# Ordering of the masked-row scratch in the one-hot embedding lookup for fields 3, 11 and 19 of an attention-FM kernel

A Trainium2 kernel in raw Bass, reviewed for correctness before it was run.

## The reference

~~~python
import numpy as np
import jax
import jax.numpy as jnp
def _softmax(x, axis=-1):
    return jax.nn.softmax(x, axis=axis)
def _gelu(x):
    return jax.nn.gelu(x, approximate=True)
def _silu(x):
    return jax.nn.silu(x)
def _sigmoid(x):
    return jax.nn.sigmoid(x)
def _layernorm(x, axis=-1, eps=1e-05):
    m = jnp.mean(x, axis=axis, keepdims=True)
    v = jnp.var(x, axis=axis, keepdims=True)
    return (x - m) / jnp.sqrt(v + eps)
def _scatter_add(tgt, idx, src, axis=0):
    return tgt.at[idx].add(src)
def _segment_sum(src, seg, n):
    return jax.ops.segment_sum(src, seg, n)
kernel_name = 'mk_rec_standalone_d1_rec_r8_469b24'
def setup_inputs(seed: int=0):
    np.random.seed(seed)
    _w = jnp.asarray
    def _rec_inputs():
        import jax
        import jax.numpy as jnp
        _rk = jax.random.key(seed)
        r_dense = -0.00338568 + 1.0005 * jax.random.normal(jax.random.fold_in(_rk, 1), (2048, 13), jnp.float32)
        r_sparse = jnp.stack([jax.random.randint(jax.random.fold_in(jax.random.fold_in(_rk, 2), 0), (2048,), 2, 12500, jnp.int32), jax.random.randint(jax.random.fold_in(jax.random.fold_in(_rk, 2), 1), (2048,), 1, 99999, jnp.int32), jax.random.randint(jax.random.fold_in(jax.random.fold_in(_rk, 2), 2), (2048,), 0, 12500, jnp.int32), jax.random.randint(jax.random.fold_in(jax.random.fold_in(_rk, 2), 3), (2048,), 5, 12500, jnp.int32), jax.random.randint(jax.random.fold_in(jax.random.fold_in(_rk, 2), 4), (2048,), 20, 99993, jnp.int32), jax.random.randint(jax.random.fold_in(jax.random.fold_in(_rk, 2), 5), (2048,), 0, 99993, jnp.int32), jax.random.randint(jax.random.fold_in(jax.random.fold_in(_rk, 2), 6), (2048,), 2, 99999, jnp.int32), jax.random.randint(jax.random.fold_in(jax.random.fold_in(_rk, 2), 7), (2048,), 2, 99995, jnp.int32), jax.random.randint(jax.random.fold_in(jax.random.fold_in(_rk, 2), 8), (2048,), 0, 99999, jnp.int32), jax.random.randint(jax.random.fold_in(jax.random.fold_in(_rk, 2), 9), (2048,), 2, 99986, jnp.int32), jax.random.randint(jax.random.fold_in(jax.random.fold_in(_rk, 2), 10), (2048,), 4, 99999, jnp.int32), jax.random.randint(jax.random.fold_in(jax.random.fold_in(_rk, 2), 11), (2048,), 15, 99999, jnp.int32), jax.random.randint(jax.random.fold_in(jax.random.fold_in(_rk, 2), 12), (2048,), 0, 99989, jnp.int32), jax.random.randint(jax.random.fold_in(jax.random.fold_in(_rk, 2), 13), (2048,), 5, 99990, jnp.int32), jax.random.randint(jax.random.fold_in(jax.random.fold_in(_rk, 2), 14), (2048,), 2, 99996, jnp.int32), jax.random.randint(jax.random.fold_in(jax.random.fold_in(_rk, 2), 15), (2048,), 3, 99994, jnp.int32), jax.random.randint(jax.random.fold_in(jax.random.fold_in(_rk, 2), 16), (2048,), 0, 99998, jnp.int32), jax.random.randint(jax.random.fold_in(jax.random.fold_in(_rk, 2), 17), (2048,), 13, 99998, jnp.int32), jax.random.randint(jax.random.fold_in(jax.random.fold_in(_rk, 2), 18), (2048,), 10, 12498, jnp.int32), jax.random.randint(jax.random.fold_in(jax.random.fold_in(_rk, 2), 19), (2048,), 0, 99999, jnp.int32), jax.random.randint(jax.random.fold_in(jax.random.fold_in(_rk, 2), 20), (2048,), 0, 99995, jnp.int32), jax.random.randint(jax.random.fold_in(jax.random.fold_in(_rk, 2), 21), (2048,), 1, 99998, jnp.int32), jax.random.randint(jax.random.fold_in(jax.random.fold_in(_rk, 2), 22), (2048,), 1, 99997, jnp.int32), jax.random.randint(jax.random.fold_in(jax.random.fold_in(_rk, 2), 23), (2048,), 2, 99989, jnp.int32), jax.random.randint(jax.random.fold_in(jax.random.fold_in(_rk, 2), 24), (2048,), 6, 12500, jnp.int32), jax.random.randint(jax.random.fold_in(jax.random.fold_in(_rk, 2), 25), (2048,), 2, 99995, jnp.int32)], axis=1)
        return (r_dense, r_sparse)
    r_dense, r_sparse = _rec_inputs()
    def _L0_rec_setup():
        import jax, jax.numpy as jnp
        import numpy as np
        B, N_DENSE, N_FIELDS, VOCAB, EMBED_DIM, ATT_DIM = (2048, 13, 26, 12500, 32, 8)
        FIRST, SECOND = np.triu_indices(N_FIELDS, k=1)
        key = jax.random.key(seed)
        ks = jax.random.split(key, 8)
        dense = jax.random.normal(ks[0], (B, N_DENSE), dtype=jnp.float32)
        sparse = jax.random.randint(ks[1], (B, N_FIELDS), 0, VOCAB, dtype=jnp.int32)
        s = 1.0 / np.sqrt(EMBED_DIM)
        embed_tables = jax.random.normal(ks[2], (N_FIELDS, VOCAB, EMBED_DIM), dtype=jnp.float32) * 0.01
        att_w_w = jax.random.normal(ks[3], (EMBED_DIM, ATT_DIM), dtype=jnp.float32) * s
        att_w_b = jnp.zeros((ATT_DIM,), dtype=jnp.float32)
        att_d_w = jax.random.normal(ks[4], (ATT_DIM, 1), dtype=jnp.float32) * (1.0 / np.sqrt(ATT_DIM))
        att_d_b = jnp.zeros((1,), dtype=jnp.float32)
        fin_w = jax.random.normal(ks[5], (EMBED_DIM + N_DENSE, 1), dtype=jnp.float32) * 0.05
        fin_b = jnp.zeros((1,), dtype=jnp.float32)
        return {'dense': dense, 'sparse': sparse, 'embed_tables': embed_tables, 'att_w_w': att_w_w, 'att_w_b': att_w_b, 'att_d_w': att_d_w, 'att_d_b': att_d_b, 'fin_w': fin_w, 'fin_b': fin_b}
    _L0_rec_all = _L0_rec_setup()
    _L0_rec_in = {k: v for k, v in _L0_rec_all.items() if k in ('embed_tables', 'att_w_w', 'att_w_b', 'att_d_w', 'att_d_b', 'fin_w', 'fin_b')}
    del _L0_rec_all
    return {'r_dense': r_dense, 'r_sparse': r_sparse, 'L0_rec_embed_tables': _L0_rec_in['embed_tables'], 'L0_rec_att_w_w': _L0_rec_in['att_w_w'], 'L0_rec_att_w_b': _L0_rec_in['att_w_b'], 'L0_rec_att_d_w': _L0_rec_in['att_d_w'], 'L0_rec_att_d_b': _L0_rec_in['att_d_b'], 'L0_rec_fin_w': _L0_rec_in['fin_w'], 'L0_rec_fin_b': _L0_rec_in['fin_b']}
def reference(r_dense, r_sparse, L0_rec_embed_tables, L0_rec_att_w_w, L0_rec_att_w_b, L0_rec_att_d_w, L0_rec_att_d_b, L0_rec_fin_w, L0_rec_fin_b):
    import jax
    import jax.numpy as jnp
    def _L0_rec_ref(dense, sparse, embed_tables, att_w_w, att_w_b, att_d_w, att_d_b, fin_w, fin_b):
        import jax, jax.numpy as jnp
        import numpy as np
        B, N_DENSE, N_FIELDS, VOCAB, EMBED_DIM, ATT_DIM = (2048, 13, 26, 12500, 32, 8)
        FIRST, SECOND = np.triu_indices(N_FIELDS, k=1)
        emb = jax.vmap(lambda tbl, idx: tbl[idx], in_axes=(0, 1), out_axes=1)(embed_tables, sparse)
        bi = emb[:, FIRST, :] * emb[:, SECOND, :]
        a = jax.nn.relu(jnp.einsum('bpd,dh->bph', bi, att_w_w) + att_w_b)
        scores = jnp.einsum('bph,ho->bpo', a, att_d_w) + att_d_b
        att_weight = jax.nn.softmax(scores, axis=1)
        att_out = jnp.sum(att_weight * bi, axis=1)
        x = jnp.concatenate([att_out, dense], axis=-1)
        out = jax.nn.sigmoid(x @ fin_w + fin_b)
        return out.reshape(out.shape[0])
    y = _L0_rec_ref(r_dense, r_sparse, L0_rec_embed_tables, L0_rec_att_w_w, L0_rec_att_w_b, L0_rec_att_d_w, L0_rec_att_d_b, L0_rec_fin_w, L0_rec_fin_b)
    return y
_drawn_inputs = setup_inputs
def setup_inputs(seed=0):
    import zlib
    import numpy as np
    out = dict(_drawn_inputs(seed))
    spreads = {'L0_rec_att_w_b': (0.0, 2.0)}
    factors = {'L0_rec_embed_tables': 64.0, 'L0_rec_att_d_w': 64.0, 'L0_rec_att_w_w': 8.0}
    for name, (base, spread) in spreads.items():
        noise = np.random.default_rng([zlib.crc32(name.encode()), seed]).standard_normal(out[name].shape)
        drawn = base * np.exp(spread * noise) if base else spread * noise
        out[name] = jnp.asarray(drawn.astype(out[name].dtype))
    for name, factor in factors.items():
        out[name] = (out[name] * factor).astype(out[name].dtype)
    return out
~~~

## The kernel before

This version failed with a data race:

~~~text
RaceCondition: Single-core race (core 0)
WRITE(look_masked) without proper synchronization with prior op READ(look_masked) which is DVE instruction #34, but this WRITE is only synchronized with DVE instructions through #33.
Prior Instruction I-3333 : DVE TensorReduce wait:S[look_masked_done]>=1 out=[dt.float32@emb_set+416:[[3328, 128], [1, 32]]] in=[dt.float32@look_masked_set:[[448, 128], [14, 32], [1, 14]]] op=AluOpType.add axis=AxisListType.X  update:S[look_summed]++1
Current Instruction I-3335 : DVE TensorTensor wait:S[looked]>=4 out=[dt.float32@look_masked_set:[[448, 128], [1, 448]]] in=[dt.float32@looked_rows_set:[[512, 128], [1, 32], [32, 14]], dt.float32@look_mask_set+28:[[672, 128], [0, 32], [1, 14]]] op=AluOpType.mult  update:S[look_masked_done]++1
~~~

~~~python
from contextlib import ExitStack
import concourse.bass as bass
from concourse import mybir
P = 128
G = 4
COL_TILES = 4
PAIRS_C = 4
PAIRS_G = COL_TILES * PAIRS_C
TILE = P // COL_TILES
GROUPS_B = 8
ROWS_G = P // GROUPS_B
PAIRS_B = GROUPS_B * PAIRS_G
RING = 8
HIDDEN = 6
BATCH = 4
LOOK = (3, 11, 19)
LOOK_TILES = (3, 4, 4)
CHUNKS = 7
CHUNK_ROWS = 14
PART_ROWS = CHUNKS * CHUNK_ROWS
STEPS = (slice(0, 4), slice(4, 7))
STEP_FIELDS = (*range(1, 19), 20, 22)
END_STEPS = 2
FIRST_FIELDS = 13
def layout(n_fields, n_dense):
    at, cols = 0, {}
    for name, width in (("offset", n_fields), ("w", TILE), ("fin", GROUPS_B * TILE), ("d", 2 * TILE), ("bias_a", 1),
                        ("bias_s", 1), ("dense_w", n_dense), ("fin_b", 1), ("ident", P),
                        ("look_chunk", CHUNKS), ("look_row", CHUNK_ROWS)):
        cols[name] = slice(at, at + width)
        at += width
    return cols, at
def attention_fm(nc, dense, sparse, tables, params, look_index, chunk_numbers, out):
    f32, i32 = mybir.dt.float32, mybir.dt.int32
    ALU, ACT, AX = mybir.AluOpType, mybir.ActivationFunctionType, mybir.AxisListType
    B, F = sparse.shape
    V, D = tables.shape[1:]
    N_DENSE = dense.shape[1]
    T = B // P
    QUADS = T // G
    PAIRS = F * (F - 1) // 2
    GROUPS = -(-PAIRS // PAIRS_G)
    BANKS = -(-GROUPS // GROUPS_B)
    FULL = BANKS - 1
    LAST = PAIRS - (GROUPS - 1) * PAIRS_G
    LAST_C = -(-LAST // COL_TILES)
    EARLY_PAIRS = FULL * PAIRS_B
    END_GROUPS = GROUPS - FULL * GROUPS_B
    WIDTH = (GROUPS - 1) * PAIRS_G + LAST_C * COL_TILES
    COPIES = F - 1
    LOOKS = len(LOOK)
    assert P * PART_ROWS >= V and P * PART_ROWS - V <= V and LOOK[-1] < F - 1 and CHUNK_ROWS * D <= PAIRS_C * P
    steps = [(q, n, g, part) for q in range(QUADS) for n in range(LOOKS) for g in range(G - LOOK_TILES[n], G)
             for part in range(len(STEPS))]
    TILES_Q = sum(LOOK_TILES)
    STEPS_Q = TILES_Q * len(STEPS)
    AHEAD = LOOK_TILES[0] * len(STEPS)
    assert len(STEP_FIELDS) + END_STEPS == STEPS_Q and END_STEPS == len(STEPS)
    def tiles_through_look(n):
        return sum(LOOK_TILES[:n + 1])
    def first_step(q, n):
        return q * STEPS_Q + (tiles_through_look(n) - LOOK_TILES[n]) * len(STEPS)
    def steps_beside(q, f):
        if f == 0:
            return list(range(AHEAD)) if q == 0 else []
        at = AHEAD + q * STEPS_Q
        if f == F:
            return [i for i in range(at + len(STEP_FIELDS), at + STEPS_Q) if i < len(steps)]
        return [i for i in [at + STEP_FIELDS.index(f)] if i < len(steps)] if f in STEP_FIELDS else []
    def onehots_for(numbers):
        return [(steps[i][0], steps[i][1], steps[i][3]) for i in numbers if steps[i][2] == G - LOOK_TILES[steps[i][1]]]
    def tiles_ended(numbers):
        return [i // len(STEPS) for i in numbers if steps[i][3] == len(STEPS) - 1]
    for q in range(QUADS):
        for f in STEP_FIELDS:
            for i in steps_beside(q, f):
                of, n = steps[i][:2]
                assert f + 1 < LOOK[n] if of == q else of == q + 1 and LOOK[n] < f
    def gathers_of(f):
        if f in LOOK:
            return G - LOOK_TILES[LOOK.index(f)]
        return G
    assert G * D == P and B % (P * G) == 0 and RING < GROUPS and 1 < END_GROUPS
    pieces = []
    for f in range(F):
        a, end = f * (f - 1) // 2, f * (f + 1) // 2
        while a < end:
            b = min(end, (a // PAIRS_G + 1) * PAIRS_G)
            pieces.append((f, a, b))
            a = b
    PIECES = len(pieces)
    def pieces_before_field(f):
        return sum(1 for piece in pieces if piece[0] < f)
    def pieces_through_group(g):
        return sum(1 for piece in pieces if piece[1] < (g + 1) * PAIRS_G)
    def groups_of(f):
        first, end = f * (f - 1) // 2 // PAIRS_G, f * (f + 1) // 2 // PAIRS_G
        return list(range(first, GROUPS if f == F - 1 else end)) if f else []
    batch_ends = [gr for gr in range(GROUPS) if gr == GROUPS - 1 or
                  gr % BATCH == BATCH - 1 and gr < FULL * GROUPS_B or
                  gr == GROUPS - 4]
    assert groups_of(F - 1) == [GROUPS - 3, GROUPS - 2, GROUPS - 1] and groups_of(F - 2) == [GROUPS - 4]
    BATCHES = len(batch_ends)
    def batches_through_group(gr):
        return 1 + sum(1 for end in batch_ends if end < gr)
    def place(gr):
        return gr % BATCH * 2 + gr % GROUPS_B // BATCH
    EARLY_FIELD = 1 + next(f for f in range(F) if FULL * GROUPS_B in groups_of(f))
    assert EARLY_FIELD < F - 1
    def pairs_c(gr):
        return PAIRS_C if gr < GROUPS - 1 else LAST_C
    cols, _ = layout(F, N_DENSE)
    ctx = ExitStack()
    with ctx:
        def sb(name, shape, dt=f32):
            return ctx.enter_context(nc.sbuf_tensor(name, shape, dt))
        def psum(name, shape):
            return ctx.enter_context(nc.psum_tensor(name, shape, f32))
        def sem(name):
            return ctx.enter_context(nc.semaphore(name))
        par = sb("par", [P, params.shape[1]])
        ids = sb("ids", [P, T, F], i32)
        clamped = sb("clamped", [P, T, F])
        wrap = sb("wrap", [P, T, F])
        moved = sb("moved", [P, T, F])
        rows_first = sb("rows_first", [P, G, FIRST_FIELDS], i32)
        rows = sb("rows", [P, T, F], i32)
        emb = sb("emb", [P, F, G * D])
        look_table = sb("look_table", [P, LOOKS, CHUNKS, CHUNK_ROWS * D])
        index = sb("index", [QUADS * LOOKS * G, P], i32)
        index_clamped = sb("index_clamped", [QUADS * LOOKS * G, P])
        index_wrap = sb("index_wrap", [QUADS * LOOKS * G, P])
        index_part = sb("index_part", [QUADS * LOOKS * G, P])
        index_chunk = sb("index_chunk", [QUADS * LOOKS * G, P])
        chunk_of = sb("chunk_of", [P, 2, LOOKS, G * P])
        look_id = sb("look_id", [P, LOOKS, T])
        look_part = sb("look_part", [P, LOOKS, T])
        look_chunk = sb("look_chunk", [P, LOOKS, T])
        look_i = sb("look_i", [P, LOOKS, T])
        look_mask = sb("look_mask", [P, LOOKS, T, CHUNK_ROWS])
        onehot = sb("onehot", [P, CHUNKS, G * P])
        look_masked = sb("look_masked", [P, D, CHUNK_ROWS])
        emb_t = sb("emb_t", [P, COPIES, P])
        ring = sb("ring", [P, RING, PAIRS_C, COL_TILES, P])
        hidden = sb("hidden", [P, HIDDEN, PAIRS_C * P])
        second_s = sb("second_s", [P, PAIRS_C * P])
        second_f = sb("second_f", [P, PAIRS_C * P])
        score = sb("score", [P, G, WIDTH])
        final = sb("final", [P, G, WIDTH])
        expd = sb("expd", [P, G, PAIRS])
        weighed = sb("weighed", [P, PAIRS])
        neg_max = sb("neg_max", [P, G])
        neg_max_early = sb("neg_max_early", [P, G])
        neg_max_late = sb("neg_max_late", [P, G])
        rise = sb("rise", [P, G])
        fade = sb("fade", [P, G])
        early = sb("early", [P, 2, G])
        late = sb("late", [P, 2, G])
        faded = sb("faded", [P, 2, G])
        total = sb("total", [P, 2, G])
        inv = sb("inv", [P, G])
        pooled = sb("pooled", [P, T])
        feats = sb("feats", [P, T, N_DENSE])
        feats_w = sb("feats_w", [P, T, N_DENSE])
        linear = sb("linear", [P, T])
        linear_b = sb("linear_b", [P, T])
        logit = sb("logit", [P, T])
        decay = sb("decay", [P, T])
        decay1 = sb("decay1", [P, T])
        prob = sb("prob", [P, T])
        turned = psum("turned", [P, PAIRS_C, P])
        first = [psum(f"first{i}", [P, PAIRS_C * P]) for i in range(2)]
        sums_s = psum("sums_s", [P, PAIRS_C * P])
        sums_f = psum("sums_f", [P, PAIRS_C * P])
        back_s = psum("back_s", [P, PAIRS_C, P])
        back_f = psum("back_f", [P, PAIRS_C, P])
        looked_rows = psum("looked_rows", [P, PAIRS_C * P])[:, 0:CHUNK_ROWS * D]
        chunk_here = turned[:, 2, 0:CHUNKS]
        ids_in = sem("ids_in")
        offsets_in = sem("offsets_in")
        par_in = sem("par_in")
        feats_in = sem("feats_in")
        rows_steps = sem("rows_steps")
        rows_first_ready = sem("rows_first_ready")
        rows_ready = sem("rows_ready")
        gathered = [sem(f"gathered{f}") for f in range(F)]
        transposed = sem("transposed")
        look_table_in = [sem(f"look_table_in{n}") for n in range(len(LOOK))]
        index_in = sem("index_in")
        index_steps = sem("index_steps")
        index_chunk_made = sem("index_chunk_made")
        chunk_numbers_home = sem("chunk_numbers_home")
        chunk_of_in = [sem(f"chunk_of_in{i}") for i in range(2)]
        chunk_here_made = sem("chunk_here_made")
        look_id_steps = sem("look_id_steps")
        look_mask_made = sem("look_mask_made")
        onehot_made = sem("onehot_made")
        looked = sem("looked")
        look_masked_done = sem("look_masked_done")
        look_summed = sem("look_summed")
        pieces_done = sem("pieces_done")
        first_done = sem("first_done")
        relu_done = sem("relu_done")
        scores_done = sem("scores_done")
        finals_done = sem("finals_done")
        second_s_done = sem("second_s_done")
        second_f_done = sem("second_f_done")
        second_f_end_done = sem("second_f_end_done")
        back_s_done = sem("back_s_done")
        back_f_done = sem("back_f_done")
        score_done = sem("score_done")
        score_end_done = sem("score_end_done")
        final_done = sem("final_done")
        early_max_done = sem("early_max_done")
        early_exp_done = sem("early_exp_done")
        early_num_done = sem("early_num_done")
        late_max_done = sem("late_max_done")
        max_done = sem("max_done")
        rise_done = sem("rise_done")
        fade_done = sem("fade_done")
        late_exp_done = sem("late_exp_done")
        late_num_done = sem("late_num_done")
        faded_done = sem("faded_done")
        total_done = sem("total_done")
        inv_done = sem("inv_done")
        pooled_done = sem("pooled_done")
        linear_steps = sem("linear_steps")
        logit_done = sem("logit_done")
        decay_done = sem("decay_done")
        decay1_done = sem("decay1_done")
        prob_done = sem("prob_done")
        stored = sem("stored")
        def scores_in_bank(places):
            return back_s[:].rearrange("p c (e g j) -> p e g c j", g=G, j=COL_TILES)[:, places]
        def finals_in_bank(places):
            return back_f[:].rearrange("p c (j e g) -> p e g c j", e=GROUPS_B, g=G)[:, places]
        every = slice(0, GROUPS_B)
        end_whole = slice(0, GROUPS_B, 2)
        end_last = slice(place(GROUPS - 1), place(GROUPS - 1) + 1)
        assert END_GROUPS == BATCH + 1
        def pairs_of(tile, gr, n):
            cut = tile[:, :, gr * PAIRS_G:(gr + n) * PAIRS_G]
            return cut.rearrange("p g (e c j) -> p e g c j", c=PAIRS_C, j=COL_TILES)
        block = ctx.enter_context(nc.Block())
        @block.sync
        def _(sp):
            sp.dma_start(ids[:], sparse.rearrange("(p t) f -> p t f", t=T)).then_inc(ids_in, 16)
            sp.dma_start(index[:], look_index).then_inc(index_in, 16)
            stacked = tables.rearrange("f v d -> (f v) d")
            def load_table(n):
                rows_n = stacked[LOOK[n] * V:LOOK[n] * V + P * PART_ROWS]
                sp.dma_start(look_table[:, n], rows_n.rearrange("(p c i) d -> p c (i d)", p=P, c=CHUNKS)
                             ).then_inc(look_table_in[n], 16)
            def load_chunks(q):
                if q >= 2:
                    sp.wait_ge(onehot_made, (q - 1) * (LOOKS * len(STEPS)))
                sp.dma_start(chunk_of[:, q % 2].rearrange("p n b -> p (n b)"), chunk_numbers[q:q + 1].broadcast_to(
                    (P, LOOKS * G * P))).then_inc(chunk_of_in[q % 2], 16)
            load_table(0)
            sp.dma_start(feats[:], dense.rearrange("(p t) n -> p t n", t=T)).then_inc(feats_in, 16)
            sp.wait_ge(index_chunk_made, 1)
            sp.dma_start(chunk_numbers.rearrange("q (r p) -> (q r) p", p=P), index_chunk[:]
                         ).then_inc(chunk_numbers_home, 16)
            sp.wait_ge(chunk_numbers_home, 16)
            load_chunks(0)
            sp.wait_ge(chunk_of_in[0], 16)
            load_table(1)
            load_chunks(1)
            sp.wait_ge(transposed, 6)
            load_table(2)
            for q in range(2, QUADS):
                load_chunks(q)
            sp.wait_ge(prob_done, 1)
            sp.dma_start(out.rearrange("(p t) -> p t", t=T), prob[:]).then_inc(stored, 16)
            sp.wait_ge(stored, 16)
        @block.gpsimd
        def _(pool):
            stacked = tables.rearrange("f v d -> (f v) d")
            pool.wait_ge(rows_first_ready, 1)
            for q in range(QUADS):
                for f in range(F):
                    if q == 0 and f == FIRST_FIELDS:
                        pool.wait_ge(rows_ready, 1)
                    if q and gathers_of(f):
                        pool.wait_ge(transposed, (q - 1) * F + f + 1)
                    for g in range(gathers_of(f)):
                        if q == 0 and f < FIRST_FIELDS:
                            row = rows_first[:, g, f:f + 1]
                        else:
                            row = rows[:, q * G + g, f:f + 1]
                        pool.indirect_dma_start(
                            emb[:, f, g * D:(g + 1) * D], None, stacked, bass.IndirectOffsetOnAxis(ap=row, axis=0),
                        ).then_inc(gathered[f], 16)
        @block.tensor
        def _(pe):
            ident = par[:, cols["ident"]]
            w = par[:, cols["w"]]
            fin = par[:, cols["fin"]].rearrange("p (e r) -> p e r", e=GROUPS_B)
            d_sel = par[:, cols["d"]].rearrange("p (e r) -> p e r", e=2)
            pe.wait_ge(par_in, 16)
            for q in range(QUADS):
                def look_up(i):
                    of, n, g, part = steps[i]
                    pe.wait_ge(look_table_in[n], 16)
                    pe.wait_ge(onehot_made, (of * LOOKS + n) * len(STEPS) + part + 1)
                    if part == 0 and i:
                        pe.wait_ge(look_masked_done, i // len(STEPS))
                    for c in range(STEPS[part].start, STEPS[part].stop):
                        mm = nc.tensor.matmul(looked_rows, onehot[:, c, g * P:(g + 1) * P], look_table[:, n, c, :],
                                              start=c == 0, stop=c == CHUNKS - 1)
                    mm.then_inc(looked, 1)
                def beside(f):
                    for i in steps_beside(q, f):
                        look_up(i)
                def first_products(gr):
                    pe.wait_ge(pieces_done, q * PIECES + pieces_through_group(gr))
                    if gr >= 2:
                        pe.wait_ge(relu_done, q * GROUPS + (gr - 1))
                    n = pairs_c(gr)
                    for j in range(COL_TILES):
                        mm = nc.tensor.matmul(first[gr % 2][j * TILE:(j + 1) * TILE, 0:n * P], w,
                                              ring[:, gr % RING, 0:n, j, :], start=True, stop=True)
                    mm.then_inc(first_done, 1)
                def final_products(gr):
                    n, e = gr // GROUPS_B, gr % GROUPS_B
                    if e == 0 and n:
                        pe.wait_ge(second_f_done, q * FULL + n)
                    row = fin[:, place(gr), :]
                    for j in range(COL_TILES):
                        mm = nc.tensor.matmul(sums_f[j * TILE:(j + 1) * TILE, 0:pairs_c(gr) * P], row,
                                              ring[:, gr % RING, 0:pairs_c(gr), j, :], start=e == 0,
                                              stop=e == GROUPS_B - 1 or gr >= GROUPS - 2, skip_group_check=True)
                    mm.then_inc(finals_done, 1)
                def score_products(batch):
                    first_gr, end = batch_ends[batch - 1] + 1 if batch else 0, batch_ends[batch]
                    n = first_gr // GROUPS_B
                    pe.wait_ge(relu_done, q * GROUPS + (end + 1))
                    if first_gr % GROUPS_B == 0 and n:
                        pe.wait_ge(second_s_done, q * BANKS + n)
                    for gr in range(first_gr, end + 1):
                        tile, half = place(gr) // 2, place(gr) % 2
                        cut = slice(0, pairs_c(gr) * P)
                        mm = nc.tensor.matmul(sums_s[tile * TILE:(tile + 1) * TILE, cut], d_sel[:, half, :],
                                              hidden[:, gr % HIDDEN, cut], start=half == 0,
                                              stop=half == 1 or gr >= FULL * GROUPS_B, skip_group_check=True)
                    mm.then_inc(scores_done, 1)
                def finals_back(n):
                    if n < FULL:
                        pe.wait_ge(second_f_done, q * FULL + (n + 1))
                    else:
                        pe.wait_ge(second_f_end_done, q + 1)
                    if n:
                        pe.wait_ge(final_done, q * BANKS + n)
                    for c in range(PAIRS_C):
                        mm = nc.tensor.transpose(back_f[:, c, :], second_f[:, c * P:(c + 1) * P], ident)
                    mm.then_inc(back_f_done, 1)
                def scores_back(n):
                    pe.wait_ge(second_s_done, q * BANKS + (n + 1))
                    if n:
                        pe.wait_ge(score_done, q * FULL + n)
                    for c in range(PAIRS_C):
                        mm = nc.tensor.transpose(back_s[:, c, :], second_s[:, c * P:(c + 1) * P], ident)
                    mm.then_inc(back_s_done, 1)
                end_steps = steps_beside(q, F)
                beside(0)
                for f in range(1, F - 1):
                    done = groups_of(f)
                    for gr in done:
                        if gr == done[-1]:
                            beside(f)
                        first_products(gr)
                        if gr - 1 in batch_ends:
                            score_products(batch_ends.index(gr - 1))
                        final_products(gr)
                        if gr and gr % GROUPS_B == 0:
                            finals_back(gr // GROUPS_B - 1)
                            scores_back(gr // GROUPS_B - 1)
                    if not done:
                        beside(f)
                score_products(BATCHES - 2)
                first_products(GROUPS - 3)
                final_products(GROUPS - 3)
                first_products(GROUPS - 2)
                first_products(GROUPS - 1)
                final_products(GROUPS - 2)
                for i in end_steps[:1]:
                    look_up(i)
                score_products(BATCHES - 1)
                for i in end_steps[1:]:
                    look_up(i)
                final_products(GROUPS - 1)
                scores_back(FULL)
                finals_back(FULL)
        @block.scalar
        def _(act):
            act.dma_start(par[:, cols["offset"]], params[:, cols["offset"]]).then_inc(offsets_in, 16)
            rest = slice(cols["offset"].stop, params.shape[1])
            act.dma_start(par[:, rest], params[:, rest]).then_inc(par_in, 16)
            act.wait_ge(par_in, 16)
            for q in range(QUADS):
                def relu_group(gr):
                    act.wait_ge(first_done, q * GROUPS + (gr + 1))
                    if gr >= HIDDEN:
                        act.wait_ge(scores_done, q * BATCHES + batches_through_group(gr - HIDDEN))
                    cut = slice(0, pairs_c(gr) * P)
                    nc.scalar.activation(hidden[:, gr % HIDDEN, cut], first[gr % 2][:, cut], ACT.Relu,
                                         bias=par[:, cols["bias_a"]]).then_inc(relu_done, 1)
                def copy_finals(n):
                    act.wait_ge(finals_done, q * GROUPS + (n + 1) * GROUPS_B)
                    if n:
                        act.wait_ge(back_f_done, q * BANKS + n)
                    nc.scalar.activation(second_f[:], sums_f[:], ACT.Copy).then_inc(second_f_done, 1)
                def copy_scores(n):
                    act.wait_ge(scores_done, q * BATCHES + batches_through_group(min((n + 1) * GROUPS_B, GROUPS) - 1))
                    if n:
                        act.wait_ge(back_s_done, q * BANKS + n)
                    nc.scalar.activation(second_s[:], sums_s[:], ACT.Identity,
                                         bias=par[:, cols["bias_s"]]).then_inc(second_s_done, 1)
                def finals_home(n):
                    act.wait_ge(back_f_done, q * BANKS + (n + 1))
                    whole = GROUPS_B if n < FULL else END_GROUPS - 1
                    mv = nc.scalar.activation(pairs_of(final, n * GROUPS_B, whole),
                                              finals_in_bank(every if n < FULL else end_whole), ACT.Copy)
                    if n == FULL:
                        end = final[:, :, (GROUPS - 1) * PAIRS_G:].rearrange("p g (c j) -> p g c j", j=COL_TILES)
                        mv = nc.scalar.activation(end, finals_in_bank(end_last)[:, 0, :, 0:LAST_C, :], ACT.Copy)
                    mv.then_inc(final_done, 1)
                def scores_home(n):
                    act.wait_ge(back_s_done, q * BANKS + (n + 1))
                    nc.scalar.activation(pairs_of(score, n * GROUPS_B, GROUPS_B), scores_in_bank(every),
                                         ACT.Copy).then_inc(score_done, 1)
                def exponentiate_early():
                    act.wait_ge(early_max_done, q + 1)
                    for g in range(G):
                        nc.scalar.activation(expd[:, g, 0:EARLY_PAIRS], score[:, g, 0:EARLY_PAIRS], ACT.Exp,
                                             bias=neg_max_early[:, g:g + 1],
                                             accum_out=early[:, 0, g:g + 1]).then_inc(early_exp_done, 1)
                for f in range(1, F):
                    done = groups_of(f)
                    for gr in done:
                        relu_group(gr)
                        if gr == done[-1] and f == EARLY_FIELD:
                            exponentiate_early()
                        if gr % GROUPS_B == GROUPS_B - 1:
                            copy_finals(gr // GROUPS_B)
                        if gr and gr % GROUPS_B == 0:
                            copy_scores(gr // GROUPS_B - 1)
                            finals_home(gr // GROUPS_B - 1)
                            scores_home(gr // GROUPS_B - 1)
                copy_scores(FULL)
                finals_home(FULL)
                act.wait_ge(max_done, q + 1)
                for g in range(G):
                    nc.scalar.activation(expd[:, g, EARLY_PAIRS:], score[:, g, EARLY_PAIRS:PAIRS], ACT.Exp,
                                         bias=neg_max[:, g:g + 1],
                                         accum_out=late[:, 0, g:g + 1]).then_inc(late_exp_done, 1)
                    if g == 1:
                        act.wait_ge(rise_done, q + 1)
                        nc.scalar.activation(fade[:], rise[:], ACT.Exp).then_inc(fade_done, 1)
            act.wait_ge(logit_done, 1)
            nc.scalar.activation(decay[:], logit[:], ACT.Exp, scale=-1.0).then_inc(decay_done, 1)
        @block.vector
        def _(dve):
            dve.wait_ge(ids_in, 16)
            dve.wait_ge(offsets_in, 16)
            def make_rows(made, t, f, to, ready):
                nc.vector.tensor_scalar(clamped[:, 0:t, 0:f], ids[:, 0:t, 0:f], float(-V), float(V - 1),
                                        ALU.max, ALU.min).then_inc(rows_steps, 1)
                dve.wait_ge(rows_steps, made + 1)
                nc.vector.tensor_scalar(wrap[:, 0:t, 0:f], clamped[:, 0:t, 0:f], 0.0, float(V),
                                        ALU.is_lt, ALU.mult).then_inc(rows_steps, 1)
                offset = par[:, cols["offset"]][:, 0:f].unsqueeze(1).broadcast_to((P, t, f))
                nc.vector.tensor_tensor(moved[:, 0:t, 0:f], clamped[:, 0:t, 0:f], offset, ALU.add).then_inc(rows_steps, 1)
                dve.wait_ge(rows_steps, made + 3)
                nc.vector.tensor_tensor(to[:], moved[:, 0:t, 0:f], wrap[:, 0:t, 0:f], ALU.add).then_inc(ready, 1)
            make_rows(0, G, FIRST_FIELDS, rows_first, rows_first_ready)
            dve.wait_ge(index_in, 16)
            nc.vector.tensor_scalar(index_clamped[:], index[:], float(-V), float(V - 1), ALU.max, ALU.min
                                    ).then_inc(index_steps, 1)
            dve.wait_ge(index_steps, 1)
            nc.vector.tensor_scalar(index_wrap[:], index_clamped[:], 0.0, float(V), ALU.is_lt, ALU.mult
                                    ).then_inc(index_steps, 1)
            dve.wait_ge(index_steps, 2)
            nc.vector.scalar_tensor_tensor(index_part[:], index_clamped[:], -0.5 * (CHUNK_ROWS - 1), index_wrap[:],
                                           ALU.add, ALU.add).then_inc(index_steps, 1)
            dve.wait_ge(index_steps, 3)
            nc.vector.tensor_scalar(index_wrap[:], index_part[:], 1.0 / CHUNK_ROWS, 2.0 ** 23, ALU.mult, ALU.add
                                    ).then_inc(index_steps, 1)
            dve.wait_ge(index_steps, 4)
            nc.vector.tensor_scalar(index_chunk[:], index_wrap[:], -2.0 ** 23, None, ALU.add
                                    ).then_inc(index_chunk_made, 1)
            dve.wait_ge(rows_first_ready, 1)
            make_rows(3, T, F, rows, rows_ready)
            dve.wait_ge(rows_ready, 1)
            for n, f in enumerate(LOOK):
                made = n * 4
                nc.vector.tensor_tensor(look_id[:, n, :], clamped[:, :, f], wrap[:, :, f], ALU.add
                                        ).then_inc(look_id_steps, 1)
                dve.wait_ge(look_id_steps, made + 1)
                nc.vector.tensor_scalar(look_part[:, n, :], look_id[:, n, :], 1.0 / CHUNK_ROWS,
                                        -0.5 * (CHUNK_ROWS - 1) / CHUNK_ROWS, ALU.mult, ALU.add
                                        ).then_inc(look_id_steps, 1)
                dve.wait_ge(look_id_steps, made + 2)
                nc.vector.tensor_scalar(look_chunk[:, n, :], look_part[:, n, :], 2.0 ** 23, -2.0 ** 23,
                                        ALU.add, ALU.add).then_inc(look_id_steps, 1)
                dve.wait_ge(look_id_steps, made + 3)
                nc.vector.scalar_tensor_tensor(look_i[:, n, :], look_chunk[:, n, :], float(-CHUNK_ROWS),
                                               look_id[:, n, :], ALU.mult, ALU.add).then_inc(look_id_steps, 1)
            dve.wait_ge(par_in, 16)
            dve.wait_ge(look_id_steps, 4 * LOOKS)
            rows_of = par[:, cols["look_row"]].unsqueeze(1).broadcast_to((P, LOOKS * T, CHUNK_ROWS))
            i_of = look_i[:].rearrange("p n t -> p (n t)").unsqueeze(2).broadcast_to((P, LOOKS * T, CHUNK_ROWS))
            nc.vector.tensor_tensor(look_mask[:].rearrange("p n t i -> p (n t) i"), rows_of, i_of, ALU.is_equal
                                    ).then_inc(look_mask_made, 1)
            nc.vector.tensor_copy(chunk_here, par[:, cols["look_chunk"]]).then_inc(chunk_here_made, 1)
            dve.wait_ge(look_mask_made, 1)
            dve.wait_ge(chunk_here_made, 1)
            dve.wait_ge(feats_in, 16)
            dense_w = par[:, cols["dense_w"]].unsqueeze(1).broadcast_to((P, T, N_DENSE))
            nc.vector.tensor_tensor(feats_w[:], feats[:], dense_w, ALU.mult).then_inc(linear_steps, 1)
            dve.wait_ge(linear_steps, 1)
            nc.vector.tensor_reduce(linear[:], feats_w[:], AX.X, ALU.add).then_inc(linear_steps, 1)
            dve.wait_ge(linear_steps, 2)
            nc.vector.tensor_scalar(linear_b[:], linear[:], par[:, cols["fin_b"]], None, ALU.add).then_inc(linear_steps, 1)
            for q in range(QUADS):
                def turn_field(f):
                    if f in LOOK:
                        dve.wait_ge(look_summed, q * TILES_Q + tiles_through_look(LOOK.index(f)))
                    if gathers_of(f):
                        dve.wait_ge(gathered[f], (q + 1) * (16 * gathers_of(f)))
                    if f:
                        tr = nc.vector.transpose(turned[:, f % 2, :], emb[:, f, :])
                    if f < COPIES:
                        tr = nc.vector.transpose(emb_t[:, f, :], emb[:, f, :])
                    tr.then_inc(transposed, 1)
                def make_onehots(of, n, part):
                    dve.wait_ge(chunk_of_in[of % 2], (of // 2 + 1) * 16)
                    if of or n:
                        dve.wait_ge(looked, first_step(of, n) - len(STEPS) + part + 1)
                    tiles, chunks = slice((G - LOOK_TILES[n]) * P, G * P), STEPS[part]
                    shape = (P, chunks.stop - chunks.start, LOOK_TILES[n] * P)
                    nc.vector.tensor_tensor(onehot[:, chunks, tiles],
                                            chunk_of[:, of % 2, n, tiles].unsqueeze(1).broadcast_to(shape),
                                            chunk_here[:, chunks].unsqueeze(2).broadcast_to(shape), ALU.is_equal
                                            ).then_inc(onehot_made, 1)
                def take_looked(tile):
                    of, n, g, _ = steps[tile * len(STEPS)]
                    dve.wait_ge(looked, (tile + 1) * len(STEPS))
                    mask = look_mask[:, n, of * G + g:of * G + g + 1, :].broadcast_to((P, D, CHUNK_ROWS))
                    nc.vector.tensor_tensor(look_masked[:], looked_rows.rearrange("p (i d) -> p d i", d=D), mask,
                                            ALU.mult).then_inc(look_masked_done, 1)
                    dve.wait_ge(look_masked_done, tile + 1)
                    nc.vector.tensor_reduce(emb[:, LOOK[n], g * D:(g + 1) * D], look_masked[:], AX.X, ALU.add
                                            ).then_inc(look_summed, 1)
                def pair_products(f, a, b):
                    gr, at = a // PAIRS_G, a % PAIRS_G
                    i = a - f * (f - 1) // 2
                    n = b - a
                    if at == 0 and gr >= RING:
                        dve.wait_ge(finals_done, q * GROUPS + (gr - RING + 1))
                    slot = ring[:, gr % RING].rearrange("p c j b -> p (c j) b")
                    nc.vector.tensor_tensor(slot[:, at:at + n, :], emb_t[:, i:i + n, :],
                                            turned[:, f % 2, :].unsqueeze(1).broadcast_to((P, n, P)),
                                            ALU.mult).then_inc(pieces_done, 1)
                if q == 0:
                    for i in steps_beside(q, 0):
                        for of, n, part in onehots_for([i]):
                            make_onehots(of, n, part)
                        for tile in tiles_ended([i - 1] if i else []):
                            take_looked(tile)
                for f in range(F):
                    for of, n, part in onehots_for(steps_beside(q, f) if f else []):
                        make_onehots(of, n, part)
                    turn_field(f)
                    dve.wait_ge(transposed, q * F + (f + 1))
                    for field, a, b in pieces:
                        if field == f:
                            pair_products(f, a, b)
                    for tile in tiles_ended(steps_beside(q, f - 1)[-1:] if f else []):
                        take_looked(tile)
                    if f == EARLY_FIELD:
                        dve.wait_ge(score_done, (q + 1) * FULL)
                        nc.vector.tensor_reduce(neg_max_early[:], score[:, :, 0:EARLY_PAIRS], AX.X, ALU.max,
                                                negate=True).then_inc(early_max_done, 1)
                dve.wait_ge(final_done, q * BANKS + FULL)
                for g in range(G):
                    dve.wait_ge(early_exp_done, q * G + (g + 1))
                    nc.vector.tensor_tensor_reduce(
                        out=weighed[:, 0:EARLY_PAIRS], in0=expd[:, g, 0:EARLY_PAIRS],
                        in1=final[:, g, 0:EARLY_PAIRS], scale=1.0, scalar=0.0, op0=ALU.mult, op1=ALU.add,
                        accum_out=early[:, 1, g:g + 1]).then_inc(early_num_done, 1)
                dve.wait_ge(finals_done, (q + 1) * GROUPS)
                dve.wait_ge(back_f_done, q * BANKS + FULL)
                nc.vector.tensor_copy(second_f[:], sums_f[:]).then_inc(second_f_end_done, 1)
                for tile in tiles_ended(steps_beside(q, F)):
                    take_looked(tile)
                dve.wait_ge(back_s_done, (q + 1) * BANKS)
                nc.vector.tensor_copy(pairs_of(score, FULL * GROUPS_B, END_GROUPS - 1),
                                      scores_in_bank(end_whole))
                end = score[:, :, (GROUPS - 1) * PAIRS_G:].rearrange("p g (c j) -> p g c j", j=COL_TILES)
                nc.vector.tensor_copy(end, scores_in_bank(end_last)[:, 0, :, 0:LAST_C, :]
                                      ).then_inc(score_end_done, 1)
                dve.wait_ge(score_end_done, q + 1)
                nc.vector.tensor_reduce(neg_max_late[:], score[:, :, EARLY_PAIRS:PAIRS], AX.X, ALU.max,
                                        negate=True).then_inc(late_max_done, 1)
                dve.wait_ge(late_max_done, q + 1)
                nc.vector.tensor_tensor(neg_max[:], neg_max_early[:], neg_max_late[:], ALU.min).then_inc(max_done, 1)
                dve.wait_ge(max_done, q + 1)
                nc.vector.tensor_tensor(rise[:], neg_max[:], neg_max_early[:], ALU.subtract).then_inc(rise_done, 1)
                dve.wait_ge(final_done, (q + 1) * BANKS)
                for g in range(G):
                    dve.wait_ge(late_exp_done, q * G + (g + 1))
                    if g == G - 1:
                        dve.wait_ge(faded_done, q + 1)
                        nc.vector.tensor_tensor(total[:, 0], faded[:, 0], late[:, 0], ALU.add).then_inc(total_done, 1)
                    nc.vector.tensor_tensor_reduce(
                        out=weighed[:, EARLY_PAIRS:], in0=expd[:, g, EARLY_PAIRS:],
                        in1=final[:, g, EARLY_PAIRS:PAIRS], scale=1.0, scalar=0.0, op0=ALU.mult, op1=ALU.add,
                        accum_out=late[:, 1, g:g + 1]).then_inc(late_num_done, 1)
                    if g == 1:
                        dve.wait_ge(fade_done, q + 1)
                        dve.wait_ge(early_num_done, (q + 1) * G)
                        nc.vector.tensor_tensor(faded[:], early[:], fade[:].unsqueeze(1).broadcast_to((P, 2, G)),
                                                ALU.mult).then_inc(faded_done, 1)
                dve.wait_ge(total_done, q * 2 + 1)
                nc.vector.reciprocal(inv[:], total[:, 0]).then_inc(inv_done, 1)
                dve.wait_ge(late_num_done, (q + 1) * G)
                nc.vector.tensor_tensor(total[:, 1], faded[:, 1], late[:, 1], ALU.add).then_inc(total_done, 1)
                dve.wait_ge(total_done, (q + 1) * 2)
                dve.wait_ge(inv_done, q + 1)
                nc.vector.tensor_tensor(pooled[:, q * G:(q + 1) * G], total[:, 1], inv[:], ALU.mult).then_inc(pooled_done, 1)
            dve.wait_ge(pooled_done, QUADS)
            dve.wait_ge(linear_steps, 3)
            nc.vector.tensor_tensor(logit[:], pooled[:], linear_b[:], ALU.add).then_inc(logit_done, 1)
            dve.wait_ge(decay_done, 1)
            nc.vector.tensor_scalar(decay1[:], decay[:], 1.0, None, ALU.add).then_inc(decay1_done, 1)
            dve.wait_ge(decay1_done, 1)
            nc.vector.reciprocal(prob[:], decay1[:]).then_inc(prob_done, 1)
def lay_out_params(att_w, att_b, att_d, att_d_b, fin_w, fin_b, n_fields, vocab):
    import numpy as np
    D, H = att_w.shape
    n_dense = fin_w.shape[0] - D
    cols, width = layout(n_fields, n_dense)
    par = np.zeros((P, width), np.float32)
    par[:, cols["offset"]] = np.arange(n_fields) * vocab
    w = par[:, cols["w"]]
    fin = np.zeros((P, GROUPS_B, TILE), np.float32)
    d = np.zeros((P, 2, TILE), np.float32)
    bias_a = par[:, cols["bias_a"]]
    for g in range(G):
        w[g * D:(g + 1) * D, g * H:(g + 1) * H] = att_w
        for e in range(GROUPS_B):
            fin[g * D:(g + 1) * D, e, e * G + g] = fin_w[:D, 0]
        for j in range(COL_TILES):
            r = j * TILE + g * H
            bias_a[r:r + H, 0] = att_b
            for e in range(2):
                d[r:r + H, e, e * ROWS_G + g * COL_TILES + j] = att_d[:, 0]
    par[:, cols["fin"]] = fin.reshape(P, -1)
    par[:, cols["d"]] = d.reshape(P, -1)
    par[:, cols["bias_s"]] = att_d_b
    par[:, cols["dense_w"]] = fin_w[D:, 0]
    par[:, cols["fin_b"]] = fin_b
    par[:, cols["ident"]] = np.eye(P)
    par[:, cols["look_chunk"]] = np.arange(P * CHUNKS).reshape(P, CHUNKS)
    par[:, cols["look_row"]] = np.arange(CHUNK_ROWS)
    return par
def kernel(r_dense, r_sparse, L0_rec_embed_tables, L0_rec_att_w_w, L0_rec_att_w_b, L0_rec_att_d_w,
           L0_rec_att_d_b, L0_rec_fin_w, L0_rec_fin_b):
    import numpy as np
    import concourse.bacc as bacc
    from concourse.bass_utils import run_bass_kernel_spmd
    tables = np.ascontiguousarray(L0_rec_embed_tables)
    sparse = np.asarray(r_sparse)
    by_block = sparse.reshape(G, TILE, -1, G, sparse.shape[1]).transpose(3, 1, 2, 0, 4).reshape(sparse.shape)
    arrays = {
        "dense": np.ascontiguousarray(r_dense),
        "sparse": np.ascontiguousarray(by_block),
        "tables": tables,
        "params": lay_out_params(np.asarray(L0_rec_att_w_w), np.asarray(L0_rec_att_w_b), np.asarray(L0_rec_att_d_w),
                                 np.asarray(L0_rec_att_d_b), np.asarray(L0_rec_fin_w), np.asarray(L0_rec_fin_b),
                                 tables.shape[0], tables.shape[1]),
        "look_index": np.ascontiguousarray(
            by_block[:, list(LOOK)].reshape(P, -1, G, len(LOOK)).transpose(1, 3, 2, 0).reshape(-1, P)),
    }
    nc = bacc.Bacc("TRN2", target_bir_lowering=False, num_devices=1)
    args = [nc.dram_tensor(name, a.shape, mybir.dt.from_np(a.dtype), kind="ExternalInput").ap()
            for name, a in arrays.items()]
    chunk_numbers = nc.dram_tensor("chunk_numbers", (arrays["dense"].shape[0] // (P * G), len(LOOK) * G * P),
                                   mybir.dt.float32, kind="Internal").ap()
    out = nc.dram_tensor("out", (arrays["dense"].shape[0],), mybir.dt.float32, kind="ExternalOutput").ap()
    attention_fm(nc, *args, chunk_numbers, out)
    return run_bass_kernel_spmd(nc, [arrays], core_ids=[0]).results[0]["out"]
~~~

## The change

Three of the 26 fields take most of their embeddings by an on-chip lookup: a one-hot matmul picks a 14-row chunk of the table, and VectorE masks that chunk and sums it down to one row. VectorE uses a single scratch, `look_masked`, for every looked-up tile. The change makes each tile's masking wait until the previous tile's sum has finished reading the scratch, using the existing `look_summed` count. The rest of the schedule is left as it was.

~~~diff
--- before.py
+++ after.py
@@ -545,8 +545,10 @@
                                             ).then_inc(onehot_made, 1)
                 def take_looked(tile):
                     of, n, g, _ = steps[tile * len(STEPS)]
                     dve.wait_ge(looked, (tile + 1) * len(STEPS))
+                    if tile:
+                        dve.wait_ge(look_summed, tile)
                     mask = look_mask[:, n, of * G + g:of * G + g + 1, :].broadcast_to((P, D, CHUNK_ROWS))
                     nc.vector.tensor_tensor(look_masked[:], looked_rows.rearrange("p (i d) -> p d i", d=D), mask,
                                             ALU.mult).then_inc(look_masked_done, 1)
                     dve.wait_ge(look_masked_done, tile + 1)
~~~

## The check

The check is the build for the chip, then a run in the instruction-level simulator with its race detector on. The run must end, and the outputs must be finite and agree with the reference within bounds. The ways it can end:

A. it passes
B. a data race: two accesses to the same memory (SBUF, PSUM or DRAM) that nothing orders, a PSUM bank conflict among them
C. a semaphore race: a wait that different increments can meet, or an increment or clear that is not ordered with a wait and can change what the wait sees
D. deadlock or hang: instructions wait on each other for ever, whether the build finds the cycle, the simulator stops, or the run times out
E. NaN or inf turns up in an output or on the way
F. wrong values: finite, but they differ from the reference by more than the check allows
G. a read of memory that was never written or still holds another tile's data, or an access out of bounds
H. the build refuses the kernel: no space, an operand or instruction that the hardware rules do not allow, or a check of the builder such as low-precision accumulation
I. the chip stops the program with an error

## The review, before the run

**look_masked, the reported race.** VectorE alone writes and reads it. The mask of tile k now waits `look_summed >= k`, which the reduce of tile k-1 supplies. That orders DVE #35 after #34. Tiles run strictly in order: 0 and 1 in the prelude, 2 at f=1, 3 at f=3, and so on to 10 at f=17. Then 11 comes at f=19, 12 at f=23, 13 at the end of q=0, and 14 at f=3 of q=1. The awaited increment is always earlier in VectorE's own stream, so no hang comes from it. `look_summed` has one source.

**looked_rows (PSUM).** TensorE writes it in two steps per tile. VectorE waits `looked >= 2*(tile+1)`. TensorE's next part 0 waits `look_masked_done >= i // 2`. The bank has no other user, and its accumulation group is never interleaved with another one there.

**onehot.** A rewrite waits `first_step - 2 + part + 1`, which is the last earlier step that read that part. For (0,1,0) this is 5, so step 4 is done; step 5 reads chunks 4 to 6, which are disjoint. For (1,0,1) it is 22, met by step 21 beside f=16.

**chunk_of.** The q=2 load waits `onehot_made >= 6` and the q=3 load waits 12. Each is exactly the count after the last reader of that slot.

**Deadlock.** The tightest pairs:
- Step 12 on TensorE (f=7) needs tile 5, which VectorE takes at f=7 after step 11 (f=6).
- Step 24 (f=20) needs tile 11, taken at f=19.
- Step 26 needs tile 12, taken at f=23.
- `turn_field` at 3, 11 and 19 needs 3, 7 and 11 sums; these exist after f=1, 9 and 17. In q=1 the first need is 14, met by tile 13 at the end of q=0.
- In q=3 the steps stop at 87, and tile 43 is taken at f=17.

**emb.** Lookup columns g=1..3 of field 3 are disjoint from the single gather at g=0. Fields 11 and 19 have no gathers. Tiles for q+1 are written after field 3 of q was transposed, covered by the `transposed` waits.

**turned.** `chunk_here` sits in slot 2 and the transposes use slots 0 and 1. Only VectorE touches the bank. Slot f%2 is rewritten after the `transposed` wait of f-1, which covers the products of f-2.

**Other buffers.**
- Ring: `finals_done` guards groups 8 and up. The wait for all 21 at the end of q guards the next pass.
- `first` at groups 0 and 1 of q+1: the last score batch already waited for all 21 relus.
- `second_f`, `back_s`, `back_f`, `sums_*`: cross-pass reuse follows from TensorE order and its waits.
- `score`, `expd`, `early`, `late`, `final`: ordered within a pass by the score, final, max, exp, num and fade semaphores.
- PSUM takes exactly eight banks.

**Remaining suspicion on races.** `weighed` is rewritten for each g with `early_exp_done` or `late_exp_done` between and no wait that covers the previous write, so two VectorE writes are unordered by semaphore. Nothing reads `weighed`, and one engine retires these writes in order. The reported fault was a write against a prior read, a different case. No unordered VectorE read-then-write pair is left after the change.

**Numerics.** Chunk = round((r-6.5)/14) by adding 2^23. Below 2^23 the fp32 spacing is 0.5. Hence r=0, 1, 2 (-0.464, -0.393, -0.321) give -0.5, no one-hot match and a zero embedding; r=3 is a near tie. Fields 3 and 11 start at 5 and 15. Field 19 is drawn from 0 to 99998, so 2048 draws hit 0..2 with a chance of about 6%. The top index 12499 gives chunk 892, row 11, which is right. The 44 rows past V come from the next field and are finite.

**Uninitialised reads.** For n=0 only tiles 1 to 3 of `onehot` are written, and only those are read. All 448 columns of `looked_rows` are written.

Least trust: the 2^23 rounding for the smallest indices, then the unordered `weighed` rewrites.

A 81%, B 8%, C 1%, D 2%, E 1%, F 5%, G 1%, H 1%, I 0%.
Forecast: A.

## The result

The version failed with a data race.

~~~text
RaceCondition: Single-core race (core 0)
WRITE(weighed) without proper synchronization with prior op WRITE(weighed) which is DVE instruction #161, but this WRITE is only synchronized with DVE instructions through #157.
Prior Instruction I-3577 : DVE TENSOR_TENSOR_REDUCE wait:S[early_exp_done]>=1 out=[dt.float32@weighed_set:[[325, 128], [1, 256]], dt.float32@early_set+4:[[8, 128], [1, 1]]] in=[dt.float32@expd_set:[[1300, 128], [1, 256]], dt.float32@final_set:[[1312, 128], [1, 256]], 0, 1] isa_opcode=174 verify=True op_name=TENSOR_TENSOR_REDUCE rd1_en=True subdim=0 shape=CustomDveShape.TTSS imm2=0.0 row=1 perf_max=0 stateful=False 
Current Instruction I-3579 : DVE TENSOR_TENSOR_REDUCE wait:S[early_exp_done]>=2 out=[dt.float32@weighed_set:[[325, 128], [1, 256]], dt.float32@early_set+5:[[8, 128], [1, 1]]] in=[dt.float32@expd_set+325:[[1300, 128], [1, 256]], dt.float32@final_set+328:[[1312, 128], [1, 256]], 0, 1] isa_opcode=174 verify=True op_name=TENSOR_TENSOR_REDUCE rd1_en=True subdim=0 shape=CustomDveShape.TTSS imm2=0.0 row=1 perf_max=0 stateful=False 
~~~

## The repair

A later version passed the same check. Against the failing version:

~~~diff
--- before.py
+++ after.py
@@ -121,8 +121,6 @@
         par = sb("par", [P, params.shape[1]])
         ids = sb("ids", [P, T, F], i32)
         clamped = sb("clamped", [P, T, F])
-        wrap = sb("wrap", [P, T, F])
-        moved = sb("moved", [P, T, F])
         rows_first = sb("rows_first", [P, G, FIRST_FIELDS], i32)
         rows = sb("rows", [P, T, F], i32)
         emb = sb("emb", [P, F, G * D])
@@ -148,7 +146,9 @@
         score = sb("score", [P, G, WIDTH])
         final = sb("final", [P, G, WIDTH])
         expd = sb("expd", [P, G, PAIRS])
-        weighed = sb("weighed", [P, PAIRS])
+        weighed = sb("weighed", [P, G, PAIRS])
+        wrap, moved = (weighed[:].rearrange("p g e -> p (g e)")[:, i * T * F:(i + 1) * T * F].rearrange(
+            "p (t f) -> p t f", f=F) for i in range(2))
         neg_max = sb("neg_max", [P, G])
         neg_max_early = sb("neg_max_early", [P, G])
         neg_max_late = sb("neg_max_late", [P, G])
@@ -588,7 +588,7 @@
                 for g in range(G):
                     dve.wait_ge(early_exp_done, q * G + (g + 1))
                     nc.vector.tensor_tensor_reduce(
-                        out=weighed[:, 0:EARLY_PAIRS], in0=expd[:, g, 0:EARLY_PAIRS],
+                        out=weighed[:, g, 0:EARLY_PAIRS], in0=expd[:, g, 0:EARLY_PAIRS],
                         in1=final[:, g, 0:EARLY_PAIRS], scale=1.0, scalar=0.0, op0=ALU.mult, op1=ALU.add,
                         accum_out=early[:, 1, g:g + 1]).then_inc(early_num_done, 1)
                 dve.wait_ge(finals_done, (q + 1) * GROUPS)
@@ -616,7 +616,7 @@
                         dve.wait_ge(faded_done, q + 1)
                         nc.vector.tensor_tensor(total[:, 0], faded[:, 0], late[:, 0], ALU.add).then_inc(total_done, 1)
                     nc.vector.tensor_tensor_reduce(
-                        out=weighed[:, EARLY_PAIRS:], in0=expd[:, g, EARLY_PAIRS:],
+                        out=weighed[:, g, EARLY_PAIRS:], in0=expd[:, g, EARLY_PAIRS:],
                         in1=final[:, g, EARLY_PAIRS:PAIRS], scale=1.0, scalar=0.0, op0=ALU.mult, op1=ALU.add,
                         accum_out=late[:, 1, g:g + 1]).then_inc(late_num_done, 1)
                     if g == 1:
~~~

## Which parts matter

Each of these was run through the same check:

- only the part of the repair at lines 151 to 151 (from `weighed = sb("weighed", [P, PAIRS])`) of the failing version: was refused by the build ("AssertionError: ran out of SBUF while allocating tensor feats (dt.float32[128, 16, 13]); need 832B, have 704B (base=228640, top=229344) /   line 696, in kernel: attention_fm(nc, *args, chunk_numbers, out) /   line 165, in attention_fm: feats = sb("feats", [P, T, N_DENSE])")
- only the part of the repair at lines 591 to 591 (from `out=weighed[:, 0:EARLY_PAIRS], in0=expd[:, g, 0:EARLY_PAIRS],`) of the failing version: was refused by the build ("IndexError: too many indices for AP: access pattern is 2-dimensional, but 3 were indexed /   line 694, in kernel: attention_fm(nc, *args, chunk_numbers, out) /   line 462, in attention_fm: @block.vector")
- only the part of the repair at lines 619 to 619 (from `out=weighed[:, EARLY_PAIRS:], in0=expd[:, g, EARLY_PAIRS:],`) of the failing version: was refused by the build ("IndexError: too many indices for AP: access pattern is 2-dimensional, but 3 were indexed /   line 694, in kernel: attention_fm(nc, *args, chunk_numbers, out) /   line 462, in attention_fm: @block.vector")
- the repair without its part at lines 124 to 125 (from `wrap = sb("wrap", [P, T, F])`) of the failing version: was refused by the build ("AssertionError: ran out of SBUF while allocating tensor feats (dt.float32[128, 16, 13]); need 832B, have 704B (base=228640, top=229344) /   line 696, in kernel: attention_fm(nc, *args, chunk_numbers, out) /   line 165, in attention_fm: feats = sb("feats", [P, T, N_DENSE])")
- the repair without its part at lines 591 to 591 (from `out=weighed[:, 0:EARLY_PAIRS], in0=expd[:, g, 0:EARLY_PAIRS],`) of the failing version: was refused by the build ("IndexError: slice (Some(0), Some(256), None) for dimension 1 is out of range [0, 4] for [128, 4, 325] /   line 694, in kernel: attention_fm(nc, *args, chunk_numbers, out) /   line 462, in attention_fm: @block.vector")
- the repair without its part at lines 619 to 619 (from `out=weighed[:, EARLY_PAIRS:], in0=expd[:, g, EARLY_PAIRS:],`) of the failing version: was refused by the build ("IndexError: slice (Some(256), None, None) for dimension 1 is out of range [0, 4] for [128, 4, 325] /   line 694, in kernel: attention_fm(nc, *args, chunk_numbers, out) /   line 462, in attention_fm: @block.vector")

## Why

**The fault.** The scratch is `weighed = sb("weighed", [P, PAIRS])`, one row of 325 columns shared by all four `g`. In the early loop each trip writes `out=weighed[:, 0:EARLY_PAIRS]`, the same 256 columns. The only wait inside that loop is `dve.wait_ge(early_exp_done, q * G + (g + 1))`, a count that ScalarE raises. It says nothing about VectorE's previous trip. The trips do raise `early_num_done`, but VectorE waits for it only later, before `faded`.

**The numbers.** The first report gives a check on the numbering. Counting VectorE instructions without waits, the set-up has 30, the prelude's two one-hots are #31 and #32, and tile 0 is #33 (mask) and #34 (sum), as that report says.

Here #161 is the early write of g=0 in q=0. It waits `early_exp_done>=1` and its accumulator goes to `early_set+4`. Counting back, field 25 has three product pieces (pairs 300 to 303, 304 to 319, 320 to 324), which are #158 to #160. Before them stands its one transpose, #157. Before that stands the early maximum, #156.

VectorE's last wait on a count of its own is `dve.wait_ge(transposed, q * F + (f + 1))` at f=25, which covers #157. ScalarE's exponentials rest on `early_max_done`, which is #156. So the g=1 write, next in order, is ordered only "through #157", while #161 wrote the same bytes.

**Relation to the change.** These lines are the same in the version before. The earlier check stopped at `look_masked`, far earlier in VectorE's stream. The new wait on `look_summed` did its work, since the run passed that point and the passing version keeps it.

**The repair.** `weighed` becomes `[P, G, PAIRS]`, and both loops write `weighed[:, g, ...]`. The four trips now touch disjoint bytes, so no two trips of one loop need ordering. Within one g, the early columns 0:256 and the late columns 256:325 are disjoint too. From one q to the next, `dve.wait_ge(early_num_done, (q + 1) * G)` and `dve.wait_ge(late_num_done, (q + 1) * G)` order the reuse. The overlap is really removed, not hidden.

The late loop has the same shape: no wait on `late_num_done` stands between its trips. The wait on `faded_done` at g=3 covers g=0 and g=1 but not g=2. Whether the checker would have reported it was not run, because the run stops at the first race.

**The lines about `wrap` and `moved`.** They have nothing to do with the race; they pay for the space. The larger scratch costs 3900 B more per partition, and `wrap` and `moved` give back 1664 B each by becoming views of it. The part runs decide this: with line 151 alone, and with the repair lacking lines 124 to 125, the build ran out of SBUF at `feats`. The aliases are safe, as their last reads are followed by the waits on `rows_ready` and `look_id_steps`, long before the first `weighed` write.

The other part runs were refused for index mismatches. They show that the new shape and the two new indexings must go together. None isolates the early loop from the late one. Keeping the small scratch and waiting for `early_num_done` and `late_num_done` from the previous trip should also remove the race (not run).

## On a chip

Probably only the checker objects. By the code, no instruction reads `weighed` after these writes; the sums that are used leave through `accum_out` into a separate cell for each g. No skill page says whether two unwaited VectorE writes to the same bytes land in order, but here the order would not change any value used.

## The review in hindsight

The review found the very place and argued it away, though it kept it second under least trust: "so two VectorE writes are unordered by semaphore. Nothing reads `weighed`, and one engine retires these writes in order." It then set the place aside because "The reported fault was a write against a prior read, a different case", put 8% on B and forecast A.

Two things were assumed there without checking. One was that program order on one engine counts as ordering. The report on the earlier version already refuted that for the checker: two instructions on VectorE, one after the other, and the later "only synchronized with DVE instructions through #33". The other was that a write after a write is judged more mildly than a write after a read. The wording of case B, "two accesses to the same memory … that nothing orders", makes no such exception, and whether the bytes are ever read does not enter it.

The closing sentence, "No unordered VectorE read-then-write pair is left", searched only for the kind of pair already reported. Asking who waits for `early_num_done` inside the loop gives the answer: nobody before `faded`. The account of the `look_masked` wait itself was right.

## What to carry to other kernels

A discarded full-size output, kept only because the instruction must write it, is still a buffer: give each trip its own bytes, or wait for the previous trip's count on the same engine, and check what orders the next reuse of those bytes. On VectorE the race check ordered instructions by semaphore waits, not by program order, and it reported write after write as well as write after read. After a repair of one race, list every scratch that is rewritten without a wait that covers both its last writer and its last readers, since the check stops at the first one. Enlarging a scratch can exhaust SBUF, so look for dead buffers that can share it, and check that their last accesses are waited for first.
